# A change to a kernel

A Trainium2 kernel in raw Bass. Each change is traced through the code before it is run; then its result is given, and at the end why.

## The inputs

The reference program's inputs, by name, type and shape:

~~~text
x: float32 [6250, 128]
src: int32 [206250]
dst: int32 [206250]
edge_attr_128: float32 [206250, 128]
L0_gnn_w_self: float32 [128, 128]
L0_gnn_b_self: float32 [128]
L0_gnn_w_neigh: float32 [128, 128]
L0_gnn_b_neigh: float32 [128]
L1_gnn_u: float32 [64, 64]
L1_gnn_W1: float32 [256, 256]
L1_gnn_b1: float32 [256]
L1_gnn_W2: float32 [256, 256]
L1_gnn_b2: float32 [256]
L1_gnn_W3: float32 [448, 256]
L1_gnn_b3: float32 [256]
L1_gnn_W4: float32 [256, 128]
L1_gnn_b4: float32 [128]
L2_gnn_We: float32 [128, 128]
L2_gnn_be: float32 [128]
L2_gnn_W1: float32 [256, 128]
L2_gnn_b1: float32 [128]
L2_gnn_W2: float32 [128, 128]
L2_gnn_b2: float32 [128]
L3_gnn_W: float32 [128, 128]
L3_gnn_att_src: float32 [1, 4, 32]
L3_gnn_att_dst: float32 [1, 4, 32]
L3_gnn_bias: float32 [128]
L3_gnn_gamma: float32 [128]
L3_gnn_beta: float32 [128]
~~~

## The kernel

This version passes the check below. Parts that the changes do not touch are left out, as marked.

~~~python
from collections import namedtuple
from contextlib import ExitStack
import numpy as np
import concourse.bass as bass
from concourse import mybir
F32 = mybir.dt.float32
I32 = mybir.dt.int32
FR = mybir.dt.float32r
BF = mybir.dt.bfloat16
ALU = mybir.AluOpType
ACT = mybir.ActivationFunctionType
AX = mybir.AxisListType
P = 128
G = 4
BIG = 3.0e38
HROW = 132
HB = 136
S = 7
GT = P // S
SL = S * GT
X2W = HROW + 5
YW = 258
Dense = namedtuple("Dense", "code hot adj count low blank sum kept node add clear")
def plan(n_nodes, n_edges, n_rand):
    nb = -(-n_nodes // P)
    nt = -(-n_edges // (P * G)) * G
    lo, hi = [], []
    for b in range(nb):
# ... lines 29 to 33 left out
        lo.append(max(0, int(ends[0] // P)))
        hi.append(min(nt, int(-(-ends[1] // P))))
    lo[0], hi[-1] = 0, nt
    first = [min(b for b in range(nb) if lo[b] <= t < hi[b]) for t in range(nt)]
    last = [max(b for b in range(nb) if lo[b] <= t < hi[b]) for t in range(nt)]
    return nb, nt, lo, hi, first, last
# ... lines 40 to 71 left out
        at, gone, before = self.at, self.gone, self.steps
# ... lines 73 to 77 left out
def build(nc, n_nodes, n_edges, n_rand, a, out):
    NB, NT, LO, HI, FIRST, LAST = plan(n_nodes, n_edges, n_rand)
    NS, B0, B1 = groups(NT, FIRST, LAST)
    NG = NT // G
    NTP = -(-NT // P)
    NBP = NB * P
    NRING = 27
# ... lines 85 to 90 stand in the diff
    NCB = -(-NB // CB)
    THIRD = -(-NB // 3)
    PARTS = [min(THIRD, NB - THIRD * k) for k in range(3)]
    NAT = 4
    SPLIT = 4097.0
    PIECE = next(n for n in range(2048, 0, -1) if NB * SL % n == 0)
    assert max(LAST[t] - FIRST[t] for t in range(NT)) <= 1 and max(B1[s] - B0[s] for s in range(NS)) <= 1
    assert (NRING * G) % GT == 0
    END = [min(GT * s + GT, NT) - 1 for s in range(NS)]
    SLO = [min(s for s in range(NS) if B0[s] <= b <= B1[s]) for b in range(NB)]
    SHI = [max(s for s in range(NS) if B0[s] <= b <= B1[s]) for b in range(NB)]
    LASTS = {}
    for b in range(NB):
        LASTS.setdefault(SHI[b], []).append(b)
    ctx = ExitStack()
    with ctx:
        def sb(name, shape, dt=F32, c=ctx):
            return c.enter_context(nc.sbuf_tensor(name, shape, dt))
        def sem(name):
            return ctx.enter_context(nc.semaphore(name))
        def wide(s):
            return (B1[s] - B0[s] + 1) * P
# ... lines 113 to 119 left out
        atab = nc.dram_tensor("atab", [NS * P, NB * SL], BF)
        src = sb("src", [P, NT], I32)
        slot = sb("slot", [P, NS * GT])
        node = sb("node", [P, NS])
        xs = sb("xs", [P, NB, P])
        hs = sb("hs", [P, NB, HB])
        nd = sb("nd", [P, NB, 4])
        am = sb("am", [P, 8])
        iob = sb("iob", [P, P], BF)
# ... lines 129 to 135 stand in the diff
        ident = sb("ident", [P, P])
        ones = sb("ones", [1, P])
        onec = sb("onec", [P, 1])
        epsc = sb("epsc", [P, 1])
        wA = sb("wA", [P, 2, P])
        w1e = sb("w1e", [P, 256])
        w1x = sb("w1x", [P, 256])
# ... lines 143 to 168 left out
        held = sb("held", [P, ND, 384])
        gathering = ExitStack()
        halves0 = ExitStack()
        xhl = sb("xhl", [P, NB, YW], FR, c=halves0)
        at0 = sb("at0", [P, 2, NB * SL], FR, c=halves0)
        halves0.close()
        ring = sb("ring", [P, NRING * G * HROW], c=gathering)
        oh = sb("oh", [P, 2, GT * (SL + S)], c=gathering)
        bank = [ctx.enter_context(nc.psum_tensor(f"bank{i}", [P, 512], F32)) for i in range(8)]
        A, SUM = bank[0:2], bank[2:4]
        BT, BO = bank[6], bank[7]
        def heads(x):
            return x.rearrange("p (h c) -> p h c", h=4)
        def slots_of(s, i):
            return oh[:, s % 2, SL * i:SL * i + SL]
        def slots_all(s):
            return oh[:, s % 2, :].rearrange("p (i c) -> p i c", c=SL + S)[:, :, 0:S]
        s_const = sem("s_const")
        s_src, s_idx, s_w, s_x = (sem(f"s_{n}") for n in ("src", "idx", "w", "x"))
        s_xhi, s_xlo = (sem(f"s_x{n}") for n in ("hi", "lo"))
        s_prep_v, s_prep_t, s_prep_a = (sem(f"s_prep_{n}") for n in "vta")
        s_row = [sem(f"s_row{i}") for i in range(NRING)]
        s_ea = [sem(f"s_ea{i}") for i in range(NR1)]
        s_mid = sem("s_mid")
        s_tick, s_own, s_idle = sem("s_tick"), sem("s_own"), sem("s_idle")
# ... lines 194 to 201 left out
        over0 = sb("over0", [P, 2, CB * P], c=pre)
# ... lines 203 to 210 left out
        def x_part(c):
            return slice(CB * c, min(CB * c + CB, NB))
# ... lines 213 to 279 left out
        def prep_vector(e):
# ... lines 281 to 283 left out
            e.tensor_tensor(slot[:, 0:NT], d_cur, d_head, ALU.subtract).then_inc(s_prep_v, 1)
            e.tensor_tensor(span[:, 0, :], ends[:, 0, :], ends[:, 2, :], ALU.subtract).then_inc(s_prep_v, 1)
            e.tensor_tensor(span[:, 3, :], ends[:, 1, :], ends[:, 2, :], ALU.subtract).then_inc(s_prep_v, 1)
            e.tensor_tensor(span[:, 2, :], ends[:, 1, :], ends[:, 0, :], ALU.subtract).then_inc(s_prep_v, 1)
            e.wait_ge(s_prep_v, 4)
            e.tensor_tensor(span[:, 1, :], span[:, 3, :], ends[:, 3, :], ALU.subtract).then_inc(s_prep_v, 1)
# ... lines 290 to 293 left out
            e.tensor_tensor(tmp[:, :], d_nxt, d_cur, ALU.subtract).then_inc(s_prep_v, 1)
# ... lines 295 to 297 left out
            e.tensor_tensor(tmp[:, 0:NT - 1], d_cur[:, 1:NT], d_cur[:, 0:NT - 1], ALU.subtract).then_inc(s_prep_v, 1)
# ... lines 299 to 314 left out
            e.tensor_tensor(node[0:SL, :], dslot[0:SL, :], sbase[0:SL, :], ALU.subtract).then_inc(s_prep_v, 1)
            e.wait_ge(s_prep_v, 24)
            e.tensor_scalar(node[0:SL, :], node[0:SL, :], small[0:SL, 0:1], None, ALU.add).then_inc(s_prep_v, 1)
# ... lines 318 to 322 left out
            for c in range(NCB + 1):
                if c < NCB:
# ... lines 325 to 328 left out
                    e.scalar_tensor_tensor(out=u, in0=xs[:, b, :], scalar=SPLIT, in1=xs[:, b, :], op0=ALU.mult,
                                           op1=ALU.subtract).then_inc(s_xhi, 1)
                if c:
# ... lines 332 to 334 left out
                    e.scalar_tensor_tensor(out=xhl[:, b, 0:128], in0=xs[:, b, :], scalar=SPLIT, in1=u, op0=ALU.mult,
                                           op1=ALU.subtract).then_inc(s_xhi, 1)
# ... lines 337 to 344 left out
            e.tensor_copy(flagi[:, :], bank[0][0:1, 0:1]).then_inc(s_prep_v, 1)
        def prep_tensor(e):
# ... lines 347 to 354 left out
            e.matmul(bank[2][:, 0:128], l2e[:, :], l2w1[:, 1, :], start=True, stop=True).then_inc(s_prep_t, 1)
            e.matmul(bank[3][:, 0:128], cols[:, 2:3].broadcast_to([P, P]), l2w1[:, 1, :], start=True,
                     stop=True).then_inc(s_prep_t, 1)
            for m in range(2):
                e.matmul(bank[4][:, m:m + 1], w3c[:, m * P:(m + 1) * P], u0[:, :], start=True, stop=False)
                e.matmul(bank[4][:, m:m + 1], rows[0:1, 768 + m * P:768 + (m + 1) * P], ones[0:1, 0:1], start=False,
                         stop=True).then_inc(s_prep_t, 1)
            e.wait_ge(s_prep_v, 19)
            e.matmul(bank[0][0:1, 0:1], flag[:, 5:6], onec[:, :], start=True, stop=True).then_inc(s_prep_t, 1)
        def prep_scalar(e):
            e.wait_ge(s_prep_t, 2)
            e.activation(w23[:, :, :], BT[:, :].rearrange("p (c n) -> p c n", c=2), ACT.Copy).then_inc(s_prep_a, 1)
            e.wait_ge(s_prep_t, 3)
            e.activation(b2w3[:, :], BO[0:1, 0:256], ACT.Copy).then_inc(s_prep_a, 1)
            e.wait_ge(s_prep_t, 4)
            e.activation(wew[:, :], bank[2][:, 0:128], ACT.Copy).then_inc(s_prep_a, 1)
            e.wait_ge(s_prep_t, 5)
            e.activation(bew[:, :], bank[3][:, 0:128], ACT.Copy).then_inc(s_prep_a, 1)
            e.wait_ge(s_prep_t, 7)
            e.activation(cols[:, 4:6], bank[4][:, 0:2], ACT.Copy).then_inc(s_prep_a, 1)
        with nc.Block() as block:
            block.gpsimd(prep_pool)
            block.sync(prep_sync)
            block.vector(prep_vector)
            block.tensor(prep_tensor)
            block.scalar(prep_scalar)
        pre.close()
        strays = nc.values_load(flagi[0:1, 0:1], min_val=0, max_val=5 * P)
# ... lines 383 to 390 stand in the diff
                sem(f"s_{n}1") for n in ("mean", "turn", "turned", "hid", "hidden", "lin", "norm", "root", "tx", "xT", "y",
                                         "yout"))
            s_store0 = [sem(f"s_store0_{i}") for i in range(2)]
            s_part2 = [sem(f"s_part2_{i}") for i in range(NAT)]
            s_split2, s_full2v, s_full2a, s_sum2, s_low2, s_kept2, s_node2, s_add2, s_clear2 = (
                sem(f"s_{n}2") for n in ("split", "full_v", "full_a", "sum", "low", "kept", "node", "add", "clear"))
            s_in2, s_turn2, s_hid2, s_lin2, s_norm2, s_root2, s_tx2, s_xT2, s_h2, s_hout2 = (
                sem(f"s_{n}2") for n in ("in", "turn", "hid", "lin", "norm", "root", "tx", "xT", "h", "hout"))
            v3, a3 = sem("s_post3_v"), sem("s_post3_a")
            s_ptab, s_htab, s_out = (sem(f"s_{n}") for n in ("ptab", "htab", "out"))
# ... lines 401 to 406 stand in the diff
                               for i in range(3))
            gint = gint.bitcast(I32)
            l3 = ExitStack()
            hots = sb("hots", [P, GT, S], c=l3)
            pk = sb("pk", [P, GT, 4], c=l3)
            ohT = sb("ohT", [P, P], c=l3)
# ... lines 413 to 420 left out
            x2 = sb("x2", [P, 4, 2, X2W], c=l3)
            zt = sb("zt", [P, GT, 4], c=l3)
            zl = sb("zl", [P, GT, 4], c=l3)
            m3 = sb("m3", [P, 3, 4], c=l3)
            w3h = sb("w3h", [P, 3, 4], c=l3)
            part = sb("part", [P, 2, P], c=l3)
            l3.close()
# ... lines 428 to 436 stand in the diff
            rv1 = view(NR1, 384)
            hbf = hflat.bitcast(BF)
            hotU = hbf[:, 0:NU * P].rearrange("p (n c) -> p n c", n=NU)
            hotV = hbf[:, NU * P:NU * (P + 352)].rearrange("p (n c) -> p n c", n=NU)
            ADJ = bank[1], bank[4], bank[5]
            AT = tuple(at0[:, i, :].rearrange("p (b c) -> p b c", c=SL) for i in range(2))
# ... lines 443 to 457 left out
            def slot_hots(e, s, s_oh, s_sum):
                if s >= 2:
                    e.wait_ge(s_sum, END[s - 2] + 1)
                e.tensor_tensor(slots_all(s), iota[:, 0:S].unsqueeze(1).broadcast_to([P, GT, S]),
                                slot[:, GT * s:GT * s + GT].unsqueeze(2).broadcast_to([P, GT, S]),
                                ALU.is_equal).then_inc(s_oh, 1)
            def node_hots(e, s, s_node, s_add, n, added):
                if s >= n:
# ... lines 466 to 476 stand in the diff
            def tail1(b):
                return bank[6 + b % 2]
            def add_nodes(e, b, w, c0, s_node, s_kept, per, s_read, reads, s_add):
                e.wait_ge(s_node, SHI[b] + 1)
                e.wait_ge(s_kept, per * (SHI[b] + 1))
                if b:
# ... lines 483 to 489 stand in the diff
                hots = {}
                for s in range(NS):
                    hots.setdefault(max(0, GT * s - GT // 2 + lag), []).append(s)
                nodes = {END[s] + lag + 8: s for s in range(NS)}
                keeps = {END[s] + lag + 9: s for s in range(NS)}
                adds = {END[s] + lag + GT + 1: s for s in range(NS)}
                at = tails({END[s] + lag + GT + 1: bs for s, bs in LASTS.items()}, offs, near, far)
                return max(at) + 1, hots, nodes, keeps, adds, at
            def codes(e, d, s):
                n = END[s] - GT * s + 1
# ... lines 500 to 504 left out
                if s >= 2:
                    e.wait_ge(d.hot, 2 * (END[s - 2] + 1))
# ... lines 507 to 527 left out
            def dense_blank(e, d, q):
                n = END[NS - 1] - GT * (NS - 1) + 1
                if q == NT and n < GT:
                    e.wait_ge(d.sum, NS - 2)
                    e.wait_ge(s_store0[(NS - 1) % 2], 16 * ((NS - 1) // 2))
                    e.memset(AT[(NS - 1) % 2].bitcast(F32)[:, :, S * n:SL], 0.0).then_inc(d.blank, 1)
            def dense_counts(e, d, q):
                if 1 <= q <= NT:
# ... lines 536 to 538 left out
                    if i == 0 and s >= 2:
                        e.wait_ge(d.sum, s - 1)
                        e.wait_ge(s_store0[s % 2], 16 * (s // 2))
                    e.activation(AT[s % 2][:, :, S * i:S * i + S],
                                 ADJ[t % 3][:, 0:S * NB].rearrange("p (b j) -> p b j", j=S), ACT.Copy).then_inc(d.count, 1)
            def halves_kept(e, d, s):
                e.wait_ge(d.sum, s + 1)
                if s >= ND:
                    e.wait_ge(d.add, B1[s - ND] + 1)
                e.activation(held[0:SL, s % ND, 128:YW], SUM[s % 2][0:SL, 128:YW], ACT.Copy).then_inc(d.low, 1)
            def halves_added(e, d, s):
                h = held[0:SL, s % ND, 128:256]
                e.wait_ge(d.low, s + 1)
                e.tensor_tensor(h, SUM[s % 2][0:SL, 0:128], h, ALU.add).then_inc(d.kept, 1)
# ... lines 553 to 559 left out
            def dense_sums(e, d, q):
                g, i = q // GT - 1, q % GT
                if 0 <= g < NS:
                    if i == 0:
                        e.wait_ge(d.count, END[g] + 1)
                        if g == NS - 1 and END[g] - GT * g + 1 < GT:
                            e.wait_ge(d.blank, 1)
                        if g >= 2:
                            e.wait_ge(d.kept, g - 1)
                    for h in range(NB * i // GT, NB * (i + 1) // GT):
                        if g == 0 and h % CB == 0:
                            e.wait_ge(s_xlo, h // CB + 1)
                        m = e.matmul(SUM[g % 2][0:SL, 0:YW], AT[g % 2][:, h, :], xhl[:, h, :], start=h == 0,
                                     stop=h == NB - 1)
                    if i == GT - 1:
                        m.then_inc(d.sum, 1)
            N0, _, NODES0, KEEPS0, ADDS0, W0 = places(
                GT, (8, 14, 20, 26, 32, 33, 34, 35, 36, 42, 48, 54, 60, 62), GT, 64)
            def vector_post0(e, b, k):
                n, d, x, o = 5 * b, nd[:, b, :], xs[:, b, :], tail1(b)
                if k == 0:
                    e.wait_ge(d0.add, b + 1)
                    m = 6 * b
                    e.tensor_copy(d[:, 0:1], acc1(b, 129)[:, 128:129]).then_inc(s_mean0, 1)
# ... lines 584 to 592 left out
                    e.tensor_scalar(mS[:, 0:128], acc1(b, 129)[:, 0:128], d[:, 2:3], None, ALU.mult).then_inc(s_mean0, 1)
# ... lines 594 to 604 left out
                elif k == 8:
                    e.wait_ge(s_norm0, n + 4)
                    e.tensor_scalar(x, r[:, :], mv[:, 0:1], sd[:, 1:2], ALU.subtract, ALU.mult).then_inc(s_norm0, 1)
            def scalar_post0(e, b, k):
                o = tail1(b)
                if k == 2:
# ... lines 611 to 613 left out
                    e.activation(tS[:, 0:2, :], o[:, 0:256].rearrange("p (c n) -> p c n", c=2), ACT.Copy).then_inc(
                        s_turned0, 1)
                elif k == 6:
                    e.wait_ge(s_norm0, 5 * b + 3)
                    e.activation(sd[:, 0:1], mv[:, 1:2], ACT.Sqrt, bias=epsc[:, 0:1]).then_inc(s_root0, 1)
                elif k == 10:
# ... lines 620 to 622 left out
                    e.activation(xT[:, 0, :], o[:, 0:128], ACT.Copy).then_inc(s_xT0, 1)
                elif k == 12:
# ... lines 625 to 627 left out
                    e.activation(pO[:, :], o[:, 0:256], ACT.Copy).then_inc(s_pO0, 1)
# ... lines 629 to 652 left out
            def pool0(e):
                for c in range(NCB):
                    b = x_part(c)
                    e.tensor_tensor(xhl[:, b, 128:256], xs[:, b, :], xhl[:, b, 0:128].bitcast(F32), ALU.subtract).then_inc(
                        s_xlo, 1)
                for s in range(NS):
                    e.wait_ge(d0.count, END[s] + 1)
                    if s == NS - 1 and END[s] - GT * s + 1 < GT:
# ... lines 661 to 664 left out
                e.wait_ge(d0.sum, NS)
                for p in range(2):
                    e.wait_ge(s_store0[p], 16 * len(range(p, NS, 2)))
                e.memset(oh[:, :, :], 0.0).then_inc(d0.clear, 1)
            def vector0(e):
# ... lines 670 to 673 left out
                for q in range(N0):
# ... lines 675 to 678 left out
                    if q in NODES0:
                        node_hots(e, NODES0[q], d0.node, d0.add, ND, B1[max(0, NODES0[q] - ND)] + 1)
# ... lines 681 to 689 left out
            def tensor0(e):
                e.wait_ge(s_ones0, 1)
                for q in range(N0):
                    dense_adjacency(e, d0, q)
                    dense_sums(e, d0, q)
                    for b in LASTS.get(ADDS0.get(q), []):
                        add_nodes(e, b, 129, 128, d0.node, d0.kept, 1, s_mean0, 6, d0.add)
# ... lines 697 to 699 left out
            N1, HOTS1, NODES1, KEEPS1, ADDS1, W1 = places(
                LAG1, (8, 14, 20, 26, 32, 38, 44, 45, 46, 47, 48, 54, 60, 66, 72), GT, 64)
            MLP = bank[1], bank[4], bank[5]
            def pool1(e):
# ... lines 704 to 706 left out
                for gi in range(NG):
                    if gi >= NR1:
                        e.wait_ge(s_sum1, G * (gi - NR1 + 1))
                    for j in range(G):
                        gather(e, rv1[:, gi % NR1, j, 0:256], ptab[:, :], gi * G + j).then_inc(row_sem(1, gi)[0], 16)
            def sync1(e):
# ... lines 713 to 715 left out
                for gi in range(NG):
                    if gi >= NR1:
                        e.wait_ge(s_sum1, G * (gi - NR1 + 1))
# ... lines 719 to 724 left out
            def vector_post1(e, b, k):
                n, x = 5 * b, xs[:, b, :]
                if k == 0:
                    e.wait_ge(s_add1, b + 1)
                    if b:
                        e.wait_ge(s_turn1, b)
                    e.tensor_scalar(mS[:, :], acc1(b, 384)[:, 0:256], nd[:, b, 2:3], None, ALU.mult).then_inc(s_mean1, 1)
                    if b >= 2:
                        e.wait_ge(s_tx1, b - 1)
                    e.tensor_copy(pO[:, b % 2 * P:b % 2 * P + P], acc1(b, 384)[:, 256:384]).then_inc(s_mean1, 1)
# ... lines 735 to 745 left out
                elif k == 10:
                    e.wait_ge(s_norm1, n + 4)
                    e.tensor_scalar(x, r[:, :], mv[:, 0:1], sd[:, 1:2], ALU.subtract, ALU.mult).then_inc(s_norm1, 1)
# ... lines 749 to 752 left out
            def scalar_post1(e, b, k):
                if k == 2:
# ... lines 755 to 757 left out
                    e.activation(tS[:, :, :], tail1(b)[:, 0:384].rearrange("p (c n) -> p c n", c=3), ACT.Copy).then_inc(
                        s_turned1, 1)
                    e.activation(indr[:, :], tail1(b)[0:1, 384:512], ACT.Copy).then_inc(s_turned1, 1)
                elif k == 4:
# ... lines 762 to 764 left out
                    for m in range(2):
                        e.activation(hT[:, m, :], tail1(b)[:, m * P:(m + 1) * P], ACT.Relu, bias=cols[:, 4 + m:5 + m],
                                     scale=1.0).then_inc(s_hidden1, 1)
                elif k == 8:
                    e.wait_ge(s_norm1, 5 * b + 3)
                    e.activation(sd[:, 0:1], mv[:, 1:2], ACT.Sqrt, bias=epsc[:, 0:1]).then_inc(s_root1, 1)
                elif k == 12:
# ... lines 772 to 774 left out
                    e.activation(xT[:, :, :], tail1(b)[:, 0:256].rearrange("p (c n) -> p c n", c=2), ACT.Copy).then_inc(
                        s_xT1, 1)
            def tensor_post1(e, b, k):
                o = tail1(b)
                if k == 1:
                    e.wait_ge(s_mean1, 2 * b + 1)
# ... lines 781 to 799 left out
                    e.matmul(o[:, 0:128], ones[:, :], rows[:, 512:640], start=False, stop=True).then_inc(s_lin1, 1)
                elif k == 11:
                    e.wait_ge(s_norm1, 5 * b + 5)
                    e.wait_ge(s_mean1, 2 * b + 2)
                    e.transpose(o[:, 0:128], xs[:, b, :], ident[:, :])
                    e.transpose(o[:, 128:256], pO[:, b % 2 * P:b % 2 * P + P], ident[:, :]).then_inc(s_tx1, 1)
                elif k == 13:
# ... lines 807 to 812 stand in the diff
                e.wait_ge(s_ptab, 16 * NB)
                e.wait_ge(d0.clear, 1)
                for q in range(N1):
                    m = (q - 3) // 2
                    gi = m // 2
                    if (q - 3) % 2 == 0 and 0 <= gi < NG:
                        if m % 2 == 0:
                            e.wait_ge(*row_sem(1, gi))
                        e.wait_ge(s_mlp, m + 1)
                        e.tensor_tensor(group1(gi, m % 2), MLP[m % 3][:, :].rearrange("p (g f) -> p g f", g=2),
# ... lines 823 to 828 stand in the diff
                        vector_post1(e, b, k)
            def scalar1(e):
                for q in range(N1):
                    gi = q // G - 2
                    if 0 <= gi < NG and q % G == 0:
# ... lines 834 to 840 stand in the diff
                e.wait_ge(s_pO0, NB)
                for q in range(N1):
                    m = q // 2
                    gi, h = m // 2, m % 2
                    if q % 2 == 0 and gi < NG:
                        if h == 0:
                            e.wait_ge(s_eat[gi % NEA], 16 * (gi // NEA + 1))
# ... lines 848 to 852 left out
                        w.then_inc(s_mlp, 1)
                    t = q - LAG1
                    if 0 <= t < NT:
                        s, i = t // GT, t % GT
                        if t % G == 0:
                            e.wait_ge(s_relu, t // G + 1)
                            e.wait_ge(s_ea[t // G % NR1], 16 * (t // G // NR1 + 1))
# ... lines 860 to 870 stand in the diff
                0, (8, 14, 20, 26, 32, 33, 34, 35, 36, 42, 48, 54, 60, 62), GT, 64)
            def by_vector(u):
                return u > 3 and u % 2 == 1
            def full2(u):
                v = by_vector(u)
                return s_full2v if v else s_full2a, sum(by_vector(w) == v for w in range(u + 1))
            FULL2 = {}
            for u in range(3 * NS):
                FULL2.setdefault(max(0, GT // 3 * u - 11), []).append(u)
            def pool2(e):
                e.wait_ge(s_sum2, 3 * NS)
                e.memset(oh[:, :, :], 0.0).then_inc(s_clear2, 1)
            def sync2(e):
                e.wait_ge(s_sum1, NT)
                e.wait_ge(s_mlp, 2 * NG)
                for u in range(3 * NS):
                    if u >= NAT:
                        e.wait_ge(*full2(u - NAT))
                    c, n = u % 3 * THIRD * SL, PARTS[u % 3] * SL
                    e.dma_start(adjb[:, u % NAT, 0:n], atab[u // 3 * P:(u // 3 + 1) * P, c:c + n]).then_inc(
                        s_part2[u % NAT], 16)
            def part_ready(e, u):
                e.wait_ge(s_part2[u % NAT], 16 * (u // NAT + 1))
# ... lines 894 to 896 left out
                return adj[:, u % 3, 0:n], adjb[:, u % NAT, 0:n]
            def split2(e, c):
                b = slice(CB * c, min(CB * c + CB, NB))
                y, hi, lo = hs[:, b, 0:128], yhl[:, b, 0:128], yhl[:, b, 128:256]
                u = over[:, c % 2, 0:(b.stop - b.start) * P].rearrange("p (b f) -> p b f", f=P)
# ... lines 902 to 904 left out
                e.scalar_tensor_tensor(out=u, in0=y, scalar=SPLIT, in1=y, op0=ALU.mult, op1=ALU.subtract).then_inc(s_split2, 1)
                e.wait_ge(s_split2, 3 * c + 1)
                e.scalar_tensor_tensor(out=hi, in0=y, scalar=SPLIT, in1=u, op0=ALU.mult, op1=ALU.subtract).then_inc(s_split2, 1)
                e.wait_ge(s_split2, 3 * c + 2)
                e.tensor_tensor(lo, y, hi.bitcast(F32), ALU.subtract).then_inc(s_split2, 1)
            def vector_post2(e, b, k):
                n, x, o = 5 * b, xs[:, b, :], tail1(b)
                if k == 0:
# ... lines 913 to 915 left out
                    e.tensor_tensor(mS[:, 0:128], acc1(b, 128), hs[:, b, 0:128], ALU.add).then_inc(s_in2, 1)
# ... lines 917 to 927 left out
                elif k == 8:
                    e.wait_ge(s_norm2, n + 4)
                    e.tensor_scalar(x, r[:, :], mv[:, 0:1], sd[:, 1:2], ALU.subtract, ALU.mult).then_inc(s_norm2, 1)
            def scalar_post2(e, b, k):
                o = tail1(b)
                if k == 2:
# ... lines 934 to 936 left out
                    e.activation(tS[:, 0, :], o[:, 0:128], ACT.Relu, bias=cols[:, 3:4], scale=1.0).then_inc(s_hid2, 1)
                elif k == 6:
                    e.wait_ge(s_norm2, 5 * b + 3)
                    e.activation(sd[:, 0:1], mv[:, 1:2], ACT.Sqrt, bias=epsc[:, 0:1]).then_inc(s_root2, 1)
                elif k == 10:
# ... lines 942 to 944 left out
                    e.activation(xT[:, 0, :], o[:, 0:128], ACT.Copy).then_inc(s_xT2, 1)
                elif k == 12:
                    e.wait_ge(s_h2, b + 1)
                    e.activation(hs[:, b, :], o[:, 0:HB], ACT.Copy).then_inc(s_hout2, 1)
# ... lines 949 to 951 left out
            def tensor_post2(e, b, k):
# ... lines 953 to 961 left out
                    e.matmul(o[:, 0:128], ones[:, :], rows[:, 640:768], start=False, stop=True).then_inc(s_lin2, 1)
                elif k == 9:
                    e.wait_ge(s_norm2, 5 * b + 5)
                    e.transpose(o[:, 0:128], xs[:, b, :], ident[:, :]).then_inc(s_tx2, 1)
                elif k == 11:
                    e.wait_ge(s_xT2, b + 1)
# ... lines 968 to 973 stand in the diff
                    for u in FULL2.get(q, []):
                        if by_vector(u):
                            e.tensor_copy(*part_ready(e, u)).then_inc(s_full2v, 1)
                    if q - 1 in KEEPS2:
                        s = KEEPS2[q - 1]
                        h = held[0:SL, s % ND, :]
                        e.wait_ge(s_low2, s + 1)
                        e.tensor_tensor(h[:, 128:256], SUM[s % 2][0:SL, 0:128], h[:, 0:128], ALU.add).then_inc(s_kept2, 1)
                    if q in NODES2:
                        node_hots(e, NODES2[q], s_node2, s_add2, ND, B1[max(0, NODES2[q] - ND)] + 1)
                    for b, k in W2.get(q, []):
# ... lines 985 to 990 stand in the diff
                            e.activation(*part_ready(e, u), ACT.Copy).then_inc(s_full2a, 1)
                    if q in KEEPS2:
                        s = KEEPS2[q]
                        e.wait_ge(s_sum2, 3 * s + 3)
                        if s >= ND:
                            e.wait_ge(s_add2, B1[s - ND] + 1)
                        e.activation(held[0:SL, s % ND, 0:128], SUM[s % 2][0:SL, 128:256], ACT.Copy).then_inc(s_low2, 1)
                    for b, k in W2.get(q, []):
                        scalar_post2(e, b, k)
            def tensor2(e):
                e.wait_ge(s_yout1, NB)
                for q in range(N2):
                    g, i = q // GT, q % GT
                    for h in range(NB * i // GT, NB * (i + 1) // GT) if g < NS else ():
                        u, c = 3 * g + h // THIRD, h % THIRD
# ... lines 1006 to 1009 left out
                        if g == 0 and h % CB == 0:
                            e.wait_ge(s_split2, 3 * (h // CB) + 3)
                        m = e.matmul(SUM[g % 2][0:SL, 0:256], adj[:, u % 3, c * SL:c * SL + SL], yhl[:, h, :],
# ... lines 1013 to 1015 left out
                    for b in LASTS.get(ADDS2.get(q), []):
                        add_nodes(e, b, 128, 128, s_node2, s_kept2, 1, s_in2, 1, s_add2)
# ... lines 1018 to 1023 left out
            s_hots, s_pack, s_ohT, s_turn, s_rT, s_spread, s_o2, s_o2T, s_dst, s_top, s_most, s_logit_in, s_logit, s_exp, \
                s_weigh = (sem(f"s_{n}") for n in ("hots", "pack", "ohT", "turn", "rT", "spread", "o2", "o2T", "dst", "top",
                                                   "most", "logit_in", "logit", "exp", "weigh"))
            def tiles(s):
                return END[s] - GT * s + 1
# ... lines 1029 to 1031 left out
            def pool3(e):
                e.wait_ge(s_htab, 16 * NB)
                for gi in range(NG):
                    if gi >= NRING:
                        e.wait_ge(s_sum3, G * (gi - NRING + 1))
# ... lines 1037 to 1045 left out
            def front3(e, s, k):
                n = TOP3 * s
                if k == 0:
                    slot_hots(e, s, s_oh3, s_sum3)
# ... lines 1050 to 1054 left out
                elif k == 1:
                    node_hots(e, s, s_node3, s_add3, 4, s - 3)
# ... lines 1057 to 1059 left out
                elif k == 5:
                    e.wait_ge(s_spread, s + 1)
                    e.wait_ge(s_top, n + 1)
                    e.tensor_tensor(tops[0:SL, :, :], bank[5][0:SL, :].rearrange("p (h e) -> p h e", h=4),
# ... lines 1064 to 1067 left out
                elif k == 7:
                    e.wait_ge(s_dst, s + 1)
                    e.wait_ge(s_top, n + 3)
                    e.tensor_tensor(lim[0:SL, 4:8], bank[7][0:SL, 0:4], top[0:SL, :], ALU.add).then_inc(s_top, 1)
                    e.tensor_copy(lim[0:SL, 0:4], bank[7][0:SL, 0:4]).then_inc(s_top, 1)
# ... lines 1073 to 1077 left out
                elif k == 9:
# ... lines 1079 to 1081 left out
                    if s >= 4:
                        e.wait_ge(s_add3, s - 3)
                    e.tensor_scalar(x2[0:SL, s % 4, :, HROW + 4], par[0:SL, :], used[0:SL, 0:1], None, ALU.mult).then_inc(
                        s_top, 1)
                elif k == 10:
                    e.wait_ge(s_top, n + 9)
                    for i in range(2):
                        e.tensor_scalar(x2[0:SL, s % 4, i, HROW:HROW + 4], lim[0:SL, 4:8],
                                        x2[0:SL, s % 4, i, HROW + 4:HROW + 5], None, ALU.mult).then_inc(s_most, 1)
                elif k == 12:
                    m = tiles(s)
                    e.wait_ge(s_logit_in, s + 1)
                    z = bank[7][:, 16:16 + 8 * GT].rearrange("p (t q) -> p t q", q=8)
# ... lines 1095 to 1102 left out
                elif k == 14:
                    m = tiles(s)
                    z = bank[7][:, 16:16 + 8 * GT].rearrange("p (t q) -> p t q", q=8)
                    e.wait_ge(s_logit, LOG3 * s + 2)
                    e.tensor_tensor(zl[:, 0:m, :], zl[:, 0:m, :], z[:, 0:m, 4:8], ALU.subtract).then_inc(s_logit, 1)
            def vector_post3(e, b, k):
                n, z, d, x = V3 * b, small[:, 8:12], small[:, 16:20], hs[:, b, :]
                acc = A[b % 2][:, 0:2 * X2W].rearrange("p (s q) -> p s q", s=2)
                m, pen, most, den = mS[:, 0:128], small[:, 20:22], small[:, 24:28], small[:, 32:40].rearrange(
                    "p (s h) -> p s h", s=2)
                if k == 0:
                    e.wait_ge(s_add3, SHI[b] + 1)
                    e.tensor_tensor(z, x[:, 128:132], x[:, 132:136], ALU.add).then_inc(v3, 1)
                    e.tensor_scalar(pen, acc[:, :, X2W - 1], 0.0, -BIG, ALU.is_equal, ALU.mult).then_inc(v3, 1)
# ... lines 1117 to 1124 left out
                elif k == 3:
                    e.wait_ge(v3, n + 6)
                    e.tensor_tensor(m3[:, :, :], m3[:, :, :], most.unsqueeze(1).broadcast_to([P, 3, 4]), ALU.subtract).then_inc(v3, 1)
# ... lines 1128 to 1162 left out
                elif k == 16:
# ... lines 1164 to 1166 left out
                    e.tensor_scalar(r[:, :], m, mv[:, 0:1], sd[:, 1:2], ALU.subtract, ALU.mult).then_inc(v3, 1)
# ... lines 1168 to 1181 left out
                elif k == 23:
# ... lines 1183 to 1185 left out
                    e.tensor_scalar(mS[:, 128:256], m, mv[:, 0:1], sd[:, 1:2], ALU.subtract, ALU.mult).then_inc(v3, 1)
            def scalar_post3(e, b, k):
                if k == 5:
                    e.wait_ge(v3, V3 * b + 8)
                    e.activation(w3h[:, :, :], m3[:, :, :], ACT.Exp, bias=0.0, scale=1.0).then_inc(a3, 1)
                elif k == 15 or k == 22:
                    e.wait_ge(v3, V3 * b + (22 if k == 15 else 29))
                    e.activation(sd[:, 0:1], mv[:, 1:2], ACT.Sqrt, bias=epsc[:, 0:1]).then_inc(a3, 1)
            def vector3(e):
                e.wait_ge(s_hout2, NB)
                e.wait_ge(s_clear2, 1)
                for u in range(NS + 8):
                    f, g = u - 1, u - 2
                    for k in range(GT):
                        t = GT * g + k
                        if 0 <= g < NS and k % CH == 0 and t <= END[g]:
                            o, n = t % (NRING * G), min(CH, END[g] + 1 - t)
# ... lines 1203 to 1210 left out
            def scalar3(e):
                for u in range(NS + 8):
                    f, c = u - 1, u - 3
                    for k in range(GT):
                        if 0 <= c < NS and k == 0:
                            e.wait_ge(s_sum3, END[c] + 1)
                            if c >= 4:
                                e.wait_ge(s_add3, c - 3)
                            for i in range(2):
                                e.activation(x2[0:SL, c % 4, i, 0:HROW], SUM[c % 2][0:SL, 0:HROW], ACT.Copy, bias=0.0,
                                             scale=par[0:SL, i:i + 1]).then_inc(s_kept3, 1)
                        if 0 <= f < NS and k == 1:
                            for gi in range(GT * f // G, END[f] // G + 1):
# ... lines 1224 to 1226 left out
                            e.activation(pk[:, 0:tiles(f), :], rows3(f, tiles(f))[:, :, 128:132], ACT.Copy).then_inc(s_pack, 1)
                        if 0 <= f < NS and k == 3:
# ... lines 1229 to 1232 left out
                            e.activation(ohT[0:SL, :], bank[4][0:SL, 0:P], ACT.Copy).then_inc(s_ohT, 1)
                            if f:
                                e.wait_ge(s_spread, f)
                            e.activation(rT[0:4 * tiles(f), :], bank[4][0:4 * tiles(f), P:2 * P], ACT.Copy).then_inc(s_rT, 1)
                        if 0 <= f < NS and k == 5:
                            nb = B1[f] - B0[f] + 1
# ... lines 1239 to 1241 left out
                            e.activation(o2T[:, 0:nb, :], bank[6][:, 0:nb * SL].rearrange("p (b q) -> p b q", b=nb),
                                         ACT.Copy).then_inc(s_o2T, 1)
                        if 0 <= f < NS and k == 15:
                            e.wait_ge(s_logit, LOG3 * f + 3)
                            e.activation(rows3(f, tiles(f))[:, :, 128:132], zl[:, 0:tiles(f), :], ACT.Exp, bias=0.0,
                                         scale=1.0).then_inc(s_exp, 1)
                        for b, j in W3[GT * u + k]:
                            scalar_post3(e, b, j)
            def tensor3(e):
                e.wait_ge(s_hout2, NB)
                for u in range(NS + 4):
                    f, g, c = u - 1, u - 2, u - 3
                    for k in range(GT):
                        t = GT * g + k
                        if 0 <= f < NS and k == 2:
# ... lines 1257 to 1260 left out
                            e.transpose(bank[4][0:SL, 0:P], hots[:, :, :].rearrange("p i j -> p (i j)"), ident[:, :]).then_inc(
                                s_turn, 1)
                            e.wait_ge(s_pack, f + 1)
                            e.transpose(bank[4][0:4 * n, P:2 * P], pk[:, 0:n, :].rearrange("p i h -> p (i h)"),
                                        ident[:, :]).then_inc(s_turn, 1)
                        if 0 <= f < NS and k == 4:
# ... lines 1267 to 1269 left out
                                e.wait_ge(s_top, TOP3 * (f - 1) + 2)
                            for h in range(4):
                                m = e.matmul(bank[5][0:SL, h * P:(h + 1) * P], sel[0:4 * n, h, :], rT[0:4 * n, :], start=True,
                                             stop=True)
                            m.then_inc(s_spread, 1)
                            e.wait_ge(s_node3, f + 1)
# ... lines 1276 to 1282 stand in the diff
                            e.wait_ge(s_o2T, f + 1)
                            if f:
                                e.wait_ge(s_logit, LOG3 * f)
                            for b in range(B0[f], B1[f] + 1):
                                m = e.matmul(bank[7][0:SL, 0:4], o2T[:, b - B0[f], :], hs[:, b, 132:136], start=b == B0[f],
                                             stop=b == B1[f])
                            m.then_inc(s_dst, 1)
                        if 0 <= f < NS and k == 11:
                            e.wait_ge(s_top, TOP3 * f + 9)
                            e.matmul(bank[7][:, 16:16 + 8 * GT], ohT[0:SL, :], wide8[0:SL, :, :].rearrange("p t q -> p (t q)"),
                                     start=True, stop=True).then_inc(s_logit_in, 1)
                        if 0 <= c < NS and k == 4:
                            e.wait_ge(s_kept3, 2 * c + 2)
                            e.wait_ge(s_most, 2 * c + 2)
                            for b in range(B0[c], B1[c] + 1):
# ... lines 1298 to 1304 stand in the diff
                            e.wait_ge(s_weigh, -(-GT // CH) * g + k // CH + 1)
                            if k == 0 and g >= 2:
                                e.wait_ge(s_kept3, 2 * (g - 1))
                            e.matmul(SUM[g % 2][0:SL, 0:HROW], slots_of(g, k), rv3[:, t % (NRING * G), :], start=k == 0,
                                     stop=t == END[g]).then_inc(s_sum3, 1)
            with nc.Block() as block:
                block.gpsimd(lambda e: [f(e) for f in (pool0, pool1, pool2, pool3)])
# ... lines 1312 to 1315 left out
        def any_order():
            V, S, T, GP, D = nc.vector, nc.scalar, nc.tensor, nc.gpsimd, nc.sync
# ... lines 1318 to 1335 left out
            def copy(o, i):
                on(S).activation(o, i, ACT.Copy).then_inc(s_tick, 16)
# ... lines 1338 to 1350 left out
            def norm(o, i):
                on(V).bn_stats(out=st[:, :], in_=i).then_inc(s_tick, 16)
                on(V).bn_aggr(out=mv[:, :], in_=st[:, :]).then_inc(s_tick, 16)
                on(S).activation(sd[:, 0:1], mv[:, 1:2], ACT.Sqrt, bias=epsc[:, 0:1]).then_inc(s_tick, 16)
                on(V).reciprocal(sd[:, 1:2], sd[:, 0:1]).then_inc(s_tick, 16)
                ts(o, i, mv[:, 0:1], sd[:, 1:2], ALU.subtract, ALU.mult)
# ... lines 1357 to 1384 left out
            def end1(b):
# ... lines 1386 to 1398 left out
                for m in range(2):
                    on(S).activation(hT[:, m, :], BO[:, m * P:(m + 1) * P], ACT.Relu, bias=cols[:, 4 + m:5 + m],
                                     scale=1.0).then_inc(s_tick, 16)
# ... lines 1402 to 1411 left out
            def end2(b):
                tt(r[:, :], acc[:, 0:128], h[:, 0:128], ALU.add)
                tr(BT[:, 0:128], r[:, :])
                on(S).activation(xT[:, 0, :], BT[:, 0:128], ACT.Relu, bias=cols[:, 3:4], scale=1.0).then_inc(s_tick, 16)
# ... lines 1416 to 1424 left out
            def end3(b):
                tt(z, h[:, 128:132], h[:, 132:136], ALU.add)
                stt(z, z, 0.2, z, ALU.mult, ALU.max)
                tt(z, z, am_[:, 4:8], ALU.subtract)
                on(S).activation(w, z, ACT.Exp, bias=0.0, scale=1.0).then_inc(s_tick, 16)
# ... lines 1430 to 1449 left out
            def add_rows(n):
                mm(bank[0][:, 0:n], ohg, row[:, 0:n])
                tt(acc[:, 0:n], acc[:, 0:n], bank[0][:, 0:n], ALU.add)
# ... lines 1453 to 1459 left out
            def tile1(g, j):
# ... lines 1461 to 1463 left out
                mm(bank[2][:, 0:256], eat, w1e[:, :])
                tt(row[:, 0:256], row[:, 0:256], bank[2][:, 0:256], ALU.add)
# ... lines 1466 to 1475 left out
            def tile3_max(g, j):
                tile3(g, j)
                ts(away, dbi, pcb, -BIG, ALU.not_equal, ALU.mult)
                for i in range(4):
                    mm(bank[2][:, i * P:(i + 1) * P], row[:, 128 + i:129 + i].broadcast_to([P, P]), ident[:, :])
                v = v4.rearrange("p (h e) -> p h e", h=4)
                tt(v, bank[2][:, :].rearrange("p (h e) -> p h e", h=4), away.unsqueeze(1).broadcast_to([P, 4, P]), ALU.add)
                on(V).tensor_reduce(z4, v, AX.X, ALU.max).then_inc(s_tick, 16)
                tt(mg, mg, z4, ALU.max)
            def tile3_sum(g, j):
                tile3(g, j)
                ts(oTg, dbi, pcb, None, ALU.is_equal)
                mm(bank[2][:, 0:8], oTg, am_)
                tt(z4, row[:, 128:132], bank[2][:, 0:4], ALU.add)
                stt(l4, z4, 0.2, z4, ALU.mult, ALU.max)
                tt(l4, l4, bank[2][:, 4:8], ALU.subtract)
                ts(l4, l4, 0.0, None, ALU.min)
                on(S).activation(row[:, 128:132], l4, ACT.Exp, bias=0.0, scale=1.0).then_inc(s_tick, 16)
# ... lines 1494 to 1559 left out
def lay_out(inputs, n_nodes, n_edges, n_rand):
    nb, nt, lo, hi, first, last = plan(n_nodes, n_edges, n_rand)
# ... lines 1562 to 1618 left out
~~~

## The check

Each version is built for the chip and then run in the instruction-level simulator with its race detector on. The run must end, and the outputs must be finite and agree with the reference within bounds. A version can fail by a data race, a semaphore race, a deadlock, NaN or inf, wrong values, a read of memory that it has not written, or a refusal by the build. The simulator fills memory that was never written with NaN and refuses most reads of bytes that still belong to an earlier tile.

## Change 1, to the kernel above

~~~diff
--- before.py
+++ after.py
@@ -85,6 +85,7 @@
     NR1 = NRING * HROW // 384
     NEA = 5
     ND = 5
+    NK = 4
     NU = 4
     CMID = S * NB // 2
     CB = 6
@@ -129,7 +130,8 @@
         ioc = sb("ioc", [P, S * NB], BF)
         iota = sb("iota", [P, 256])
         npcol = sb("npcol", [P, NB])
-        oh2 = sb("oh2", [P, ND, 256])
+        oh2 = sb("oh2", [P, ND, 256], FR)
+        oh2f = oh2[:, :, :].bitcast(F32)
         sel = sb("sel", [G * GT, 4, SL])
         mine = sb("mine", [P, GT])
         par = sb("par", [P, 2])
@@ -383,8 +385,9 @@
         def expected():
             s_eat = [sem(f"s_eat{i}") for i in range(NEA)]
             d0 = Dense(*(sem(f"s_{n}0") for n in Dense._fields))
-            s_oh1, s_node1, s_sum1, s_kept1, s_add1, s_oh3, s_node3, s_sum3, s_kept3, s_add3 = (
-                sem(f"s_{n}{i}") for i in (1, 3) for n in ("oh", "node", "sum", "kept", "add"))
+            s_oh1, s_node1, s_sum1, s_kept1, s_add1, s_scaled1, s_oh3, s_node3, s_sum3, s_kept3, s_add3 = (
+                sem(f"s_{n}") for n in ("oh1", "node1", "sum1", "kept1", "add1", "scaled1", "oh3", "node3", "sum3", "kept3",
+                                        "add3"))
             s_ones0, s_mean0, s_turn0, s_turned0, s_lin0, s_norm0, s_root0, s_tx0, s_xT0, s_p0, s_pO0 = (
                 sem(f"s_{n}0") for n in ("ones", "mean", "turn", "turned", "lin", "norm", "root", "tx", "xT", "p", "pO"))
             s_mean1, s_turn1, s_turned1, s_hid1, s_hidden1, s_lin1, s_norm1, s_root1, s_tx1, s_xT1, s_y1, s_yout1 = (
@@ -401,6 +404,8 @@
             s_mlp, s_edge, s_relu = (sem(f"s_{n}") for n in ("mlp", "edge", "relu"))
             l1 = ExitStack()
             ea = sb("ea", [P, NEA, G, P], c=l1)
+            held1 = sb("held1", [P, NK, 2, 384], FR, c=l1)
+            over1 = sb("over1", [P, 2, 384], c=l1)
             l1.close()
             o = NU * (P + 352) // 2
             gint, low, code = (hflat[:, o + 2 * GT * i:o + 2 * GT * (i + 1)].rearrange("p (u c) -> p u c", u=2)
@@ -428,9 +433,9 @@
             gathering.close()
             halves2 = ExitStack()
             yhl = sb("yhl", [P, NB, 256], FR, c=halves2)
+            over = sb("over", [P, 2, CB * P], c=halves2)
+            adjb = sb("adjb", [P, NAT, THIRD * SL], BF, c=halves2)
             adj = sb("adj", [P, 3, THIRD * SL], FR, c=halves2)
-            adjb = sb("adjb", [P, NAT, THIRD * SL], BF, c=halves2)
-            over = sb("over", [P, 2, CB * P], c=halves2)
             halves2.close()
             def view(n, w):
                 return ring[:, 0:n * G * w].rearrange("p (n g f) -> p n g f", n=n, g=G)
@@ -466,11 +471,6 @@
                     e.wait_ge(s_add, added)
                 e.tensor_scalar(oh2[0:SL, s % n, 0:wide(s)], iota[0:SL, 0:wide(s)], node[0:SL, s:s + 1], None,
                                 ALU.is_equal).then_inc(s_node, 1)
-            def keep(e, s, w, s_sum, s_add, s_kept, added):
-                e.wait_ge(s_sum, END[s] + 1)
-                if s >= ND:
-                    e.wait_ge(s_add, added)
-                e.activation(held[0:SL, s % ND, 0:w], SUM[s % 2][0:SL, 0:w], ACT.Copy).then_inc(s_kept, 1)
             def acc1(b, w):
                 o = 0 if w > 256 else b % 2 * 256
                 return bank[0][:, o:o + w]
@@ -483,7 +483,7 @@
                     e.wait_ge(s_read, reads * b)
                 for s in range(SLO[b], SHI[b] + 1):
                     c = (b - B0[s]) * P
-                    m = e.matmul(acc1(b, w), oh2[0:SL, s % ND, c:c + P], held[0:SL, s % ND, c0:c0 + w], start=s == SLO[b],
+                    m = e.matmul(acc1(b, w), oh2f[0:SL, s % ND, c:c + P], held[0:SL, s % ND, c0:c0 + w], start=s == SLO[b],
                                  stop=s == SHI[b])
                 m.then_inc(s_add, 1)
             def places(lag, offs, near, far):
@@ -807,6 +807,33 @@
                     e.wait_ge(s_xT1, b + 1)
                     e.matmul(o[:, 0:128], xT[:, 0, :], l2w1[:, 0, :], start=True, stop=False)
                     e.matmul(o[:, 0:128], xT[:, 1, :], wew[:, :], start=False, stop=True).then_inc(s_y1, 1)
+            def sums_scaled(e, s):
+                e.wait_ge(s_sum1, END[s] + 1)
+                if s >= 2:
+                    e.wait_ge(s_kept1, 3 * s - 4)
+                e.activation(over1[0:SL, s % 2, :], SUM[s % 2][0:SL, 0:384], ACT.Copy, bias=0.0, scale=SPLIT).then_inc(
+                    s_scaled1, 1)
+            def sums_kept(e, s):
+                o, u, hi, lo = SUM[s % 2][0:SL, 0:384], over1[0:SL, s % 2, :], held1[0:SL, s % NK, 0, :], held1[0:SL, s % NK, 1, :]
+                e.wait_ge(s_scaled1, s + 1)
+                e.tensor_tensor(u, u, o, ALU.subtract).then_inc(s_kept1, 1)
+                e.wait_ge(s_kept1, 3 * s + 1)
+                if s >= NK:
+                    e.wait_ge(s_add1, B1[s - NK] + 1)
+                e.scalar_tensor_tensor(out=hi, in0=o, scalar=SPLIT, in1=u, op0=ALU.mult, op1=ALU.subtract).then_inc(s_kept1, 1)
+                e.wait_ge(s_kept1, 3 * s + 2)
+                e.tensor_tensor(lo, o, hi.bitcast(F32), ALU.subtract).then_inc(s_kept1, 1)
+            def halves_to_nodes(e, b):
+                e.wait_ge(s_node1, SHI[b] + 1)
+                e.wait_ge(s_kept1, 3 * (SHI[b] + 1))
+                if b:
+                    e.wait_ge(s_mean1, 2 * b)
+                for s in range(SLO[b], SHI[b] + 1):
+                    c = (b - B0[s]) * P
+                    for h in range(2):
+                        m = e.matmul(acc1(b, 384), oh2[0:SL, s % ND, c:c + P], held1[0:SL, s % NK, h, :],
+                                     start=s == SLO[b] and h == 0, stop=s == SHI[b] and h == 1)
+                m.then_inc(s_add1, 1)
             def group1(gi, h=None):
                 return rv1[:, gi % NR1, :, 0:256] if h is None else rv1[:, gi % NR1, 2 * h:2 * h + 2, 0:256]
             def vector1(e):
@@ -823,6 +850,8 @@
                                         group1(gi, m % 2), ALU.add).then_inc(s_edge, 1)
                     for s in HOTS1.get(q, []):
                         slot_hots(e, s, s_oh1, s_sum1)
+                    if q - 1 in KEEPS1:
+                        sums_kept(e, KEEPS1[q - 1])
                     if q in NODES1:
                         node_hots(e, NODES1[q], s_node1, s_add1, ND, B1[max(0, NODES1[q] - ND)] + 1)
                     for b, k in W1.get(q, []):
@@ -834,7 +863,7 @@
                         e.wait_ge(s_edge, 2 * gi + 2)
                         e.activation(group1(gi), group1(gi), ACT.Relu).then_inc(s_relu, 1)
                     if q in KEEPS1:
-                        keep(e, KEEPS1[q], 384, s_sum1, s_add1, s_kept1, B1[max(0, KEEPS1[q] - ND)] + 1)
+                        sums_scaled(e, KEEPS1[q])
                     for b, k in W1.get(q, []):
                         scalar_post1(e, b, k)
             def tensor1(e):
@@ -860,11 +889,11 @@
                         if i == 0:
                             e.wait_ge(s_oh1, s + 1)
                             if s >= 2:
-                                e.wait_ge(s_kept1, s - 1)
+                                e.wait_ge(s_kept1, 3 * (s - 1))
                         e.matmul(SUM[s % 2][0:SL, 0:384], slots_of(s, i), rv1[:, t // G % NR1, t % G, :], start=i == 0,
                                  stop=t == END[s]).then_inc(s_sum1, 1)
                     for b in LASTS.get(ADDS1.get(q), []):
-                        add_nodes(e, b, 384, 0, s_node1, s_kept1, 1, s_mean1, 2, s_add1)
+                        halves_to_nodes(e, b)
                     for b, k in W1.get(q, []):
                         tensor_post1(e, b, k)
             N2, _, NODES2, KEEPS2, ADDS2, W2 = places(
@@ -968,6 +997,7 @@
                     e.matmul(o[:, 0:HB], xT[:, 0, :], w3l[:, :], start=True, stop=True).then_inc(s_h2, 1)
             def vector2(e):
                 e.wait_ge(s_sum1, NT)
+                e.wait_ge(s_add1, NB)
                 for q in range(N2):
                     if q < NCB:
                         split2(e, q)
@@ -985,6 +1015,7 @@
                         vector_post2(e, b, k)
             def scalar2(e):
                 e.wait_ge(s_sum1, NT)
+                e.wait_ge(s_add1, NB)
                 for q in range(N2):
                     for u in FULL2.get(q, []):
                         if not by_vector(u):
@@ -1276,7 +1307,7 @@
                             if f:
                                 e.wait_ge(s_o2T, f)
                             for i in range(B1[f] - B0[f] + 1):
-                                m = e.matmul(bank[6][:, i * SL:(i + 1) * SL], oh2[0:SL, f % 4, i * P:(i + 1) * P],
+                                m = e.matmul(bank[6][:, i * SL:(i + 1) * SL], oh2f[0:SL, f % 4, i * P:(i + 1) * P],
                                              ident[0:SL, 0:SL], start=True, stop=True)
                             m.then_inc(s_o2, 1)
                         if 0 <= f < NS and k == 6:
@@ -1298,7 +1329,7 @@
                                 if c == SLO[b] and b >= 2:
                                     e.wait_ge(v3, V3 * (b - 2) + 13)
                                 o = (b - B0[c]) * P
-                                m = e.matmul(A[b % 2][:, 0:2 * X2W], oh2[0:SL, c % 4, o:o + P], x2[0:SL, c % 4, :, :].rearrange(
+                                m = e.matmul(A[b % 2][:, 0:2 * X2W], oh2f[0:SL, c % 4, o:o + P], x2[0:SL, c % 4, :, :].rearrange(
                                     "p s q -> p (s q)"), start=c == SLO[b], stop=c == SHI[b])
                             m.then_inc(s_add3, 1)
                         if 0 <= g < NS and t <= END[g]:
~~~

### Trace

1. Diff inventory, in order.
   - `NK = 4` is new.
   - `oh2` becomes FR, with an F32 view `oh2f`.
   - The semaphore tuple is spelled out and gains `s_scaled1`.
   - `held1` [P,4,2,384] FR and `over1` [P,2,384] join `ea` in `l1`.
   - The `halves2` order becomes yhl, over, adjb, adj.
   - `keep` goes, and `add_nodes` reads `oh2f`.
   - `sums_scaled` (ScalarE), `sums_kept` (VectorE) and `halves_to_nodes` (TensorE) are added, using SUM, bank 0, `s_scaled1`, `s_kept1` and `s_add1`.
   - `vector1` and `scalar1` call them. `tensor1` waits `3 * (s - 1)` and calls `halves_to_nodes`.
   - `vector2` and `scalar2` wait `s_add1 >= NB`.
   - Two layer-3 matmuls read `oh2f`.

2. Types and names. `oh2` is written by `e.tensor_scalar(oh2[0:SL, s % n, ...` as FR; the values are 0 and 1, so rounding cannot alter them. FR written by VectorE already occurs for `xhl`. `halves_to_nodes` pairs FR `oh2` with FR `held1`; the layer 0, 2 and 3 matmuls pair `oh2f` with F32 `held`, `ident` or `x2`. No printed matmul mixes the two. Contraction is 126 rows, M is 128, and 384 columns fit a 512-column bank. Whether the omitted lines use `oh2` or `keep` cannot be seen.

3. Engine rules for the split. The three VectorE instructions take `u, o`, then `o, u`, then `o, hi`: each has one PSUM input (`o`) and one SBUF input. The Trainium skill's PSUM page allows at most one PSUM tensor input on VectorE, so the limit holds. All start at partition 0. Arithmetic: `over1` = 4097·o, u = 4097·o − o, hi = 4097·o − u, lo = o − hi. This is the split already used for `xs`, and both halves enter one accumulation, so precision is kept.

4. Semaphore values by hand. Slot 0: ScalarE sets `s_scaled1`=1; VectorE goes 1, 2, 3 on `s_kept1`, waiting for 1 before hi and 2 before lo. Slot 2: ScalarE waits `3*2-4` = 2, which is slot 0's hi, the last reader of `over1[0]`; lo does not read u. PE starting slot 2 waits 3(2−1) = 3, which is slot 0's lo, the last reader of SUM[0]. For the last slot, block NB−1 waits 3·NS, the full total. Each semaphore is incremented by one engine only, so no other increment can satisfy a wait early.

5. Is there a PSUM bank conflict? ScalarE reads SUM[s%2] after `s_sum1 >= END[s]+1`; VectorE reads that bank only after `s_scaled1 >= s+1`. While VectorE works on slot s, ScalarE may read slot s+1, which is the other bank, and PE cannot rewrite the first until 3(s+1). Bank 0 is guarded by `s_mean1 >= 2*b`, since `vector_post1` increments twice per block after reading. In bank 0, start is set only at `s == SLO[b] and h == 0`, so one group clears the bits once.

6. Reuse of `held1`. For s=4, hi waits `s_add1 >= B1[0]+1`, meaning every block that reads slot 0 is finished. lo follows hi on VectorE behind that wait. `oh2` keeps depth ND=5 with its own wait. No overwrite is possible.

7. Could depth 4 deadlock? VectorE stops at tick END[s]+lag+10, about 18s+27+lag, until block B1[s−4] is added. If that block ends in slot s−1, PE adds it at 18(s−1)+17+lag+19 = 18s+18+lag. By then PE needs hots s+1, issued at vector tick 18s+9+lag, edge sums near tile 18s+18, from about vector tick 18s+25, and `s_kept1` 3s from slot s−1. All precede the stop.
   A cycle needs a block that spans s−4 through s, five slots. A slot holds 18 tiles with at most 7 node places each, 126 places against 128 nodes per block. A span of five would need `plan` to give one block a window of at least 56 tiles. This remains a small residual risk.

8. The other cross-engine order. At tick KEEPS1+1 VectorE waits for ScalarE's tick KEEPS1. ScalarE there needs PE at tick END+lag, and relus whose `s_edge` came at earlier vector ticks (4gi+5 against 4gi+8). The adds come at END+lag+19, after nodes (+8) and kept (+10). No printed wait points forward.

9. Addresses from the start of `ring`, summed from the sizes alone. ring is 27·4·132·4 = 57024 bytes; oh is 2·18·133·4 = 19152, ending at 76176. ea is 10240, ending at 86416; held1 is 12288, ending at 98704; over1 is 3072, ending at 101776. `hotV` is 352 wide, which suggests S·NB ≤ 352, so NB=50 serves as a trial. halves2 then is yhl to 51200, over to 57344, adjb (17·1008) to 74480, adj (25704) to 100184. halves0 is 51600+50400 = 102000, already above the 101776 of the new `l1`. At this size the peak does not grow.

10. Is `sync2` unsafe? Before its first `NAT` loads it waits only `s_sum1 >= NT` and `s_mlp >= 2*NG`, not `s_add1`. In the old order adjb would have reached 94040, inside held1, which PE still reads. In the new order adjb ends at 74480, inside ring and oh, whose last readers are the matmuls counted by `s_sum1`. It would reach held1 only past 86416, near NB=60. The suspicion fails at the trial size.

11. adj does cross ea, held1 and over1. Its writers are the FULL2 copies on VectorE and ScalarE, both now behind `e.wait_ge(s_add1, NB)`. The PE page states that matmuls complete in program order, so the final add follows every held1 read and ea read on PE. VectorE's held1 reads and over1's last access precede `s_kept1`, which precedes those adds.

12. Layer 0 against the new tiles. at0 overlaps held1 and over1. The first `over1` write needs `s_sum1`, which needs `s_relu`, `s_edge`, and so `vector1`'s `e.wait_ge(d0.clear, 1)`; that follows all `d0.sum` and all `s_store0` stores. Ordered.

13. Later reuse. `pool2` clears oh, now over adjb, part of over and the start of adj, after `s_sum2 >= 3*NS`, when all of these were consumed. `held` is rewritten in layer 2 behind `s_add1 >= NB`, after layer 0's reads on PE. l3 tiles lie over adj; `vector3` starts after `s_hout2` and `s_clear2`.

14. Weighing. No certain fault stands. Remaining risks are a block spanning five slots (hang), an unseen use of `oh2`, and an NB larger than the trial value. The riskiest new access is adj written over held1, closed by `e.wait_ge(s_add1, NB)` in both layer-2 streams, with adjb kept below by the new allocation order. The forecast is that this version passes.

Verdict before the run: it passes the check (chance of passing: 80 in 100).

### Result

The version passed the check. It also gave the right result on a Trainium2 chip.

## Why change 1 passed

A near version failed with a data race:

~~~text
RaceCondition: Single-core race (core 0)
WRITE(adjb) without proper synchronization with prior op READ(held1) which is DVE instruction #6067, but this WRITE is only synchronized with DVE instructions through #6063. The current op is SDMA packets on HWDGE queue of SP (qSPDynamicHW) engines 0,1,2,3,4,5,6,7,8,9,10,11,12,13,14,15 (#843 on engine 0).
Prior Instruction I-24127 : DVE TensorTensor wait:S[s_kept1]>=266 out=[dt.float32r@held1_set+384:[[3072, 126], [1, 384]]] in=[dt.float32@bank2_set:[[512, 126], [1, 384]], dt.float32@held1_set:[[3072, 126], [1, 384]]] op=AluOpType.subtract  update:S[s_kept1]++1
[cut]
~~~

From that version to this one:

~~~diff
--- before.py
+++ after.py
@@ -434,7 +434,7 @@
             halves2 = ExitStack()
             yhl = sb("yhl", [P, NB, 256], FR, c=halves2)
+            over = sb("over", [P, 2, CB * P], c=halves2)
+            adjb = sb("adjb", [P, NAT, THIRD * SL], BF, c=halves2)
             adj = sb("adj", [P, 3, THIRD * SL], FR, c=halves2)
-            adjb = sb("adjb", [P, NAT, THIRD * SL], BF, c=halves2)
-            over = sb("over", [P, 2, CB * P], c=halves2)
             halves2.close()
             def view(n, w):
@@ -998,4 +998,5 @@
             def vector2(e):
                 e.wait_ge(s_sum1, NT)
+                e.wait_ge(s_add1, NB)
                 for q in range(N2):
                     if q < NCB:
@@ -1015,4 +1016,5 @@
             def scalar2(e):
                 e.wait_ge(s_sum1, NT)
+                e.wait_ge(s_add1, NB)
                 for q in range(N2):
                     for u in FULL2.get(q, []):
~~~

The likeliest break is layer 2 reusing bytes that layer 1's new `held1` still needs. Before its first `NAT` loads `sync2` waits only for `s_sum1` and `s_mlp`; neither covers the last slots' `sums_kept` or the last node matmuls, which come later.

In the near version `adjb` followed `adj`. With NB=50, a trial value inferred from the 352 width, `adjb` spans about 76904 to 94040 and `held1` begins at about 86416. The message shows an `adjb` load racing a VectorE read waiting `s_kept1 >= 266`. Since 266 = 3·88+2, this is the `lo` subtract of slot 88, reading `hi` in `held1` slot 0. The third `adjb` buffer, about 85472 to 89756, covers those bytes.

Now `over` and `adjb` come before `adj`, so `adjb` ends at 74480, inside `oh`, whose last matmul readers `s_sum1` counts. `adj`, about 74480 to 100184, crosses `held1` instead. Its writers are the copies in `vector2` and `scalar2`, and `e.wait_ge(s_add1, NB)` in both holds them until the last `halves_to_nodes` matmul. Those matmuls wait for `s_kept1`, so the split's reads are finished too. The tensor engine page says matmuls complete in program order.

The deciding rule, shown by the message, is that a write over reused bytes must be ordered after the earlier tile's last reader. The addresses come from the code's allocation order.

The trace in hindsight. Steps 10 and 11 decided it: they placed the end of the old `adjb` inside `held1`, the new one below it, and `adj` behind `e.wait_ge(s_add1, NB)`. The near run confirms the overlap that step 10 described for the old order. Steps 9 and 10 rested on a guessed NB=50; recounted, their byte sums hold, and in the new order `adjb` would reach `held1` from NB=59. Step 2 left open whether omitted lines use `oh2` or `keep`, and step 7 left open a block spanning five slots. The pass settles both for the tested sizes; other graph sizes are not run. The correct chip result is a separate observation.

To carry over. When a new tile shares reused address space with a later phase's buffers, compute which later buffer lands on it and check that this buffer's own writer, DMA queue included, waits for the new tile's last reader, not just for the older phase's semaphores.
